# A change to a kernel

A Trainium2 kernel in raw Bass. Each change is traced through the code before it is run; then its result is given, and at the end why.

## The inputs

From the reference program:

~~~python
kernel_name = 'mk_macaron_d1_jaxref_r8_55cd96'
~~~

The reference program's inputs, by name, type and shape:

~~~text
L0_attn_x: float32 [8, 512, 128]
L0_attn_w_qkv: float32 [3072, 128]
L0_attn_w_fproj: float32 [64, 32]
L0_attn_b_fproj: float32 [64]
L0_attn_w_out: float32 [128, 1024]
L0_attn_b_out: float32 [128]
L0_ffn_gate_w: float32 [8, 128]
L0_ffn_we_gate: float32 [8, 128, 128]
L0_ffn_we_up: float32 [8, 128, 128]
L0_ffn_we_down: float32 [8, 128, 128]
L0_ffn_ws_gate: float32 [256, 128]
L0_ffn_ws_up: float32 [256, 128]
L0_ffn_ws_down: float32 [128, 256]
~~~

## The kernel

This version passes the check below. Parts that the changes do not touch are left out, as marked.

~~~python
from contextlib import ExitStack
import concourse.bass as bass
from concourse import mybir
F32 = mybir.dt.float32
F32R = mybir.dt.float32r
BF16 = mybir.dt.bfloat16
I32 = mybir.dt.int32
ALU = mybir.AluOpType
ACT = mybir.ActivationFunctionType
AX = mybir.AxisListType
P = 128
B, T, D = 8, 512, 128
TT = T // P
HEADS, DH = 16, 64
INNER = HEADS * DH
PAIRS = HEADS // 2
# ... lines 17 to 19 left out
CAPACITY = -(-5 * B * T * TOPK // (4 * E))
# ... lines 21 to 30 left out
CHUNKS = B // CB
# ... lines 32 to 48 left out
def ffn_units():
    shared, routed = range(NSH), range(NSH, GROUPS)
    first = [(b, g) for gs in (shared, routed) for b in range(CB) for g in gs]
    return first + [(b, g) for b in range(CB, B) for g in range(GROUPS)]
# ... lines 53 to 67 left out
def macaron(nc, x, w_gate_up, w_down, gate_t, w_qk, w_v, w_out, b_out, fproj, bproj,
            rope, fourier, consts, consts_b, codes, rows, out):
    with ExitStack() as ctx:
# ... lines 71 to 74 left out
        x_tok = sb("x_tok", [P, B, TT, D])
# ... lines 76 to 80 left out
        qk_hi = sb("qk_hi", [P, PAIRS, QK, P], F32R)
        qk_lo = sb("qk_lo", [P, PAIRS, QK, P], F32R)
        v_hi = sb("v_hi", [P, INNER], F32R)
        v_lo = sb("v_lo", [P, INNER], F32R)
        wo = sb("wo", [P, PAIRS, D])
# ... lines 86 to 108 left out
        st_qk = work[:, 0:PAIRS * QK * P].rearrange("p (a b n) -> p a b n", a=PAIRS, b=QK)
# ... lines 110 to 120 left out
        comb_w = sb("comb_w", [P, B * TT, E])
# ... lines 122 to 129 left out
        shifted, exps, probs, others, equal = (routing(n) for n in range(5))
        chosen = route_room[:, 5 * CT * E:7 * CT * E].rearrange("p (w t e) -> p w t e", w=TOPK, e=E)
        neg_max = sb("neg_max", [P, 2, P])
        own_rows = sb("own_rows", [P, TT])
        shift = sb("shift", [P, 2, T], F32R)
# ... lines 135 to 140 left out
        den_d = nc.dram_tensor("den_d", (B * PAIRS, 4, T // 2), F32).ap()
        rec_d = nc.dram_tensor("rec_d", (B * PAIRS, 2, T), F32).ap()
# ... lines 143 to 150 left out
        banks = ctx.enter_context(nc.psum_tensor("banks", [P, 8, T], F32))
        bank = [banks[:, i, :] for i in range(8)]
# ... lines 153 to 160 left out
        def setup_sync(sp):
# ... lines 162 to 172 left out
            for b in range(CB, B):
# ... lines 174 to 177 left out
            sp.dma_start(own_rows[:], rows).then_inc(in_att, 16)
        def attention_weights(sp):
            sp.dma_start(work[:, 0:PAIRS * QK * P], w_qk).then_inc(in_att, 16)
            sp.dma_start(st_v, w_v).then_inc(in_att, 16)
        def setup_act(act):
            act.wait_ge(in_first, 32)
            act.wait_ge(consts_ready, 5)
            for n in range(2 * CB):
                first = n // 2 * 2 * E
                ins = nc.scalar.activation(gate_hl[:, n, first:first + E], gate_w[:], ACT.Copy)
# ... lines 188 to 195 left out
        def gate_up_high(act, n):
            act.wait_ge(in_ffn, 16)
            nc.scalar.activation(gate_up_part(gu_hi[:].rearrange("p g n -> p (g n)"), n), gate_up_part(st_gu, n),
                                 ACT.Copy).then_inc(w_hi_ready, 1)
# ... lines 200 to 264 left out
        def ffn(tag, last, share_d, follow=None):
            s = {n: sem(f"{tag}_{n}") for n in (
                "normed", "xn_ready", "xn_first", "xt_ps", "x_hi_ready", "x_lo_ready", "logits_t", "logits_copied", "logits", "shifted", "exps", "masks", "pos",
# ... lines 268 to 271 left out
            XT, LP = bank[6], bank[7]
# ... lines 273 to 291 left out
            def at_least(eng, sem_, n):
                if n > 0:
                    eng.wait_ge(sem_, n)
# ... lines 295 to 303 left out
            def turned_at(i):
                return next((b for b in range(B) if DOWN_AT[last_of(b)] + 1 == i), None)
            def hid(i):
                return hid_first[i % len(hid_first)] if i < WINDOW else hid_later[i % len(hid_later)]
            def used_by(i):
                return max((n for n in range(i) if hid(n) is hid(i)), default=-1)
# ... lines 310 to 322 left out
            def pe(pe, ahead=None):
                def front(b):
                    if last and b == CB:
                        pe.wait_ge(att["den_copied"], att["ys"])
# ... lines 327 to 330 left out
                    if b >= CB:
                        pe.wait_ge(s["x_lo_ready"], b)
# ... lines 333 to 336 left out
                def logits_t(c):
                    pe.wait_ge(s["x_lo_ready"], CB * (c + 1))
# ... lines 339 to 366 left out
                def gate_up(i):
                    b, g = UNITS[i]
                    pe.wait_ge(s["x_lo_ready"], b + 1)
# ... lines 370 to 388 left out
                def transpose_y(b):
                    pe.wait_ge(s["y_copied"], b + 1)
                    pe.wait_ge(s["x_lo_ready"], fronts_before(b))
                    pe.wait_ge(s["logits_copied"], logits_before(b))
                    at_least(pe, s["x_done"], b)
                    if last and b == 0:
                        pe.wait_ge(att["y_done"], att["ys"])
# ... lines 396 to 400 left out
                def period(i):
# ... lines 402 to 404 left out
                    if turned_at(i) is not None:
                        transpose_y(turned_at(i))
                    if batch_at(i, FRONT_AT) is not None:
# ... lines 408 to 452 left out
            def fronts_before(b):
                return CB + sum(1 for i in range(DOWN_AT[last_of(b)] + 1) if batch_at(i, FRONT_AT) is not None)
            def logits_before(b):
                return 1 + sum(1 for i in range(DOWN_AT[last_of(b)] + 1) if chunk(i)[0] < CHUNKS and chunk(i)[1] == LOGITS_AT)
            def turns_before(b):
                at = next((i for i in range(N) if batch_at(i, FRONT_AT) == b), -1)
                return sum(1 for i in range(at + 1) if turned_at(i) is not None)
            def act(act, ahead=None):
                def tokens(b):
                    c = b // CB
                    if last and b == 0:
                        act.wait_ge(att["xt_ps"], B)
                    act.wait_ge(s["normed"], c + 1)
                    at_least(act, s["xt_ps"], b - 1)
                    for t in range(TT):
                        n = b % CB * TT + t
                        ins = nc.scalar.activation(xn2[b % CB][:, t, :], x_tok[:, b, t, :], ACT.Identity,
                                                   scale=rs_c[:, n:n + 1], bias=shift_c[:, n:n + 1])
                    ins.then_inc(s["xn_ready"], 1)
                def odd_tokens():
                    act.wait_ge(s["normed"], 1)
                    for t in range(TT):
                        n = TT + t
                        ins = nc.scalar.activation(xn2[1][:, t, :], x_tok[:, 1, t, :], ACT.Identity,
                                                   scale=rs_c[:, n:n + 1], bias=shift_c[:, n:n + 1])
                    ins.then_inc(s["xn_first"], 1)
                def x_high(b):
                    act.wait_ge(s["xt_ps"], b + 1)
                    nc.scalar.activation(xh(b), front_ps(b)[:], ACT.Copy).then_inc(s["x_hi_ready"], 1)
                def copy_logits(c):
                    act.wait_ge(s["logits_t"], c + 1)
                    at_least(act, s["logits"], c)
                    nc.scalar.activation(log_t[0:GATE_ROWS], logits_bank(c)[0:GATE_ROWS], ACT.Copy).then_inc(s["logits_copied"], 1)
# ... lines 486 to 488 left out
                def copy_shares(c):
# ... lines 490 to 492 left out
                    nc.scalar.activation(comb_rows, rows_ps(c), ACT.Copy).then_inc(s["rows_ready"], 1)
# ... lines 494 to 497 left out
                def copy_y(b):
                    act.wait_ge(s["down"], last_of(b) + 1)
                    at_least(act, s["yt_ps"], b)
                    nc.scalar.activation(y_f, Y[b % 2][:], ACT.Copy, scale=0.5).then_inc(s["y_copied"], 1)
                def period(i):
# ... lines 503 to 507 left out
                    if batch_at(i, FRONT_AT) is not None:
                        x_high(batch_at(i, FRONT_AT))
                    if batch_at(i, TOKENS_AT) is not None:
# ... lines 511 to 521 left out
                    if turned_at(i + 1) is not None:
# ... lines 523 to 548 left out
            def dve(dve, ahead=None):
# ... lines 550 to 565 left out
                def route(n, c):
# ... lines 567 to 586 left out
                    elif n == 6:
                        routed.mark(tt(probs, exps, per_e(rest), ALU.mult))
                    elif n in (7, 13):
                        routed.mark(reduce(best[:, n // 13], probs if n == 7 else others, AX.X, ALU.max))
                    elif n in (8, 14):
                        routed.mark(tt(equal, probs if n == 8 else others, per_e(best[:, n // 14]), ALU.is_equal))
# ... lines 593 to 598 left out
                    elif n == 12:
                        routed.mark(stt(others, chosen[:, 0], -4.0, probs, ALU.mult, ALU.add))
# ... lines 601 to 603 left out
                    elif n == 19:
                        dve.wait_ge(s["masks"], c + 1)
                        routed.mark(tt(others, probs, mask_b[:], ALU.mult))
# ... lines 607 to 619 left out
                def x_low(b):
                    dve.wait_ge(s["x_hi_ready"], b + 1)
                    tt(xl(b), front_ps(b)[:], xh(b), ALU.subtract).then_inc(s["x_lo_ready"], 1)
# ... lines 623 to 633 left out
                def residual(b):
                    dve.wait_ge(s["yt_ps"], b + 1)
                    xb = x_tok[:, b].rearrange("p t d -> p (t d)")
                    tt(xb, XT[:], xb, ALU.add).then_inc(s["x_done"], 1)
                def period(i):
# ... lines 639 to 643 left out
                    if turned_at(i) is not None:
                        residual(turned_at(i))
                    for n in first_route.get(i, ()):
                        route(n, 0)
                    if batch_at(i, FRONT_AT) is not None:
# ... lines 649 to 672 left out
                elif ahead == "low":
# ... lines 674 to 680 left out
                if not last:
# ... lines 682 to 688 left out
                    dve.wait_ge(in_x, 16 * (B - CB))
# ... lines 690 to 708 left out
            def sync(sp):
# ... lines 710 to 720 left out
                        of = share_d[c, b % CB, :, HALF_E * h:HALF_E * (h + 1), :].unsqueeze(0)
                        sp.dma_start(share[b % 2][:, h], of.broadcast_to([P, TT, HALF_E, P]))\
                          .then_inc(in_share[b % 2][h], 16)
                def store(b):
                    sp.wait_ge(s["x_done"], b + 1)
                    sp.dma_start(out[b].rearrange("(t p) d -> p t d", p=P), x_tok[:, b]).then_inc(stored, 16)
                for c in range(CHUNKS):
                    share_out(c)
                    if last and c == 0:
                        sp.wait_ge(att["den_ps"], att["ys"])
                        att["sync"](sp, True)
                    for b in range(CB * c, CB * (c + 1)):
                        share_in(b)
                        if last and b >= 3:
                            store(b - 3)
                    if not last and c == 1:
                        sp.wait_ge(s["down"], WINDOW)
                        attention_weights(sp)
                if last:
                    for b in range(B - 3, B):
                        store(b)
                    sp.wait_ge(stored, 16 * B)
            return dict(tensor=pe, scalar=act, vector=dve, gpsimd=pool, sync=sync, x_done=s["x_done"], s=s, units=N)
        def attention():
            s = {n: sem(f"att_{n}") for n in (
                "xn_ready", "xt_ps", "x_hi_ready", "x_lo_ready", "k_ps", "qk_ps", "roped",
                "turned", "with_fourier", "k_sum", "q_sum", "k_high", "q_high", "low", "v_ps", "v_ready",
                "max_ps", "maxes", "shift_ps", "shift_ready", "scores", "probs", "o_ps", "o_copied",
                "den_ps", "den_copied", "den_out", "den_in", "rec_ready", "rec_out", "o_ready",
                "y_ps", "y_done", "bias_added", "early_roped", "norms", "last_applied", "late_sum", "early_sum", "early_norm")}
            rec_in = (sem("att_rec_in0"), sem("att_rec_in1"))
            SA, SB, M2 = (banks[:, i:i + 2, :] for i in (0, 2, 4))
            S = (SB, SA, SB, SA)
            O, W, OW = bank[6], bank[7], banks[:, 6:8, :]
            M = (M2, OW, M2, OW)
            KQ, MT, XT = SA, SB[:, 0, 0:P], SB[:, 1, :]
            OWN = (slice(0, DH), slice(DH, P))
            Q, K = 0, 1
            N = B * PAIRS
            HALF = T // 2
            W_ALL = 3 + PAIRS + 2
            PERIODS = range(0, N)
            QK_FROM, V_FROM = -40, -14
            EARLY_NORM_AT = {-15: range(0, 4), -14: range(4, 7), -13: range(7, 10), -12: range(10, 13), -11: range(13, 16)}
            EARLY_FRONT_AT = -9
            EARLY_PART_AT = {-8: (0, K), -7: (0, Q), -5: (1, K), -4: (1, Q), 9: (2, K), 10: (2, Q)}
            EARLY_MAXIMA_AT, EARLY_TURN_AT, EARLY_VALUES_AT = (4, 5, 6, 7), 8, (11, 12, 13)
            EARLY_HIGH_AT = {-1: (0, K), 1: (0, Q), 9: (1, K), 10: (1, Q)}
            STATS_AT = {-6: range(0, 5), -3: range(5, 10), -2: range(10, 15), -1: range(15, 20)}
            SMALL_AT = {0: (1, 2), 1: (3, 4), 2: (5, 6), 11: range(7, 11), 12: range(11, LN_STAGES)}
            END_STATS_AT = {5: range(0, 4), 6: range(4, 8)}
            END_AT = {p: (n,) for n, p in enumerate([p for p in range(7, 28) if p % PAIRS != 4], 1) if n < LN_STAGES}
            def at_least(eng, sem_, n):
                if n > 0:
                    eng.wait_ge(sem_, n)
            ORDER = (2, 3, 0, 1)
            def own_bank(g):
# ... lines 778 to 783 stand in the diff
                return 0 <= g < N
            def value_tile(p):
                n = p + 3
                return (n // (2 * TT), n // TT % 2, n % TT) if 0 <= n < B * 2 * TT else None
            def front_at(p):
                return (p + 4) // PAIRS if (p + 4) % PAIRS == 0 and 1 <= (p + 4) // PAIRS < B else None
            def qk_high(act, b):
                act.wait_ge(in_att, 16 * 6)
                pair = bass.ds(b, 1)
                nc.scalar.activation(qk_hi[:, pair], st_qk[:, pair], ACT.Copy).then_inc(w_hi_ready, 1)
            def qk_low(dve, b):
                dve.wait_ge(w_hi_ready, b + 4)
                pair = bass.ds(b, 1)
                nc.vector.tensor_tensor(qk_lo[:, pair], st_qk[:, pair], qk_hi[:, pair],
                                        ALU.subtract).then_inc(w_lo_ready, 1)
            def sets(g):
                return (g + 1) % SETS
            def early_pe(pe, k):
                if k == EARLY_FRONT_AT:
                    pe.wait_ge(s["early_norm"], 1)
                    pe.wait_ge(ffn1["s"]["rows_ready"], CHUNKS)
                    front(0, W)
                if k in EARLY_PART_AT:
                    g, part = EARLY_PART_AT[k]
                    pe.wait_ge(w_lo_ready, 4 + g)
                    pe.wait_ge(s["x_lo_ready"], 1)
                    if part == K:
                        at_least(pe, s["roped"], g)
                        at_least(pe, s["shift_ready"], g - 1)
                    else:
                        pe.wait_ge(s["early_roped"], g + 1)
                    project(g, part, W).then_inc(s["k_ps" if part == K else "qk_ps"], 1)
                if k in EARLY_MAXIMA_AT:
                    qt = EARLY_MAXIMA_AT.index(k)
                    if qt == 0:
                        pe.wait_ge(s["k_high"], 1)
                        pe.wait_ge(s["q_high"], 1)
                        pe.wait_ge(s["roped"], 2)
                        pe.wait_ge(ffn1["x_done"], B - 1)
                    at_least(pe, s["maxes"], qt)
                    maxima_products(0, qt, banks[:, 6:8, :])
                if k == EARLY_TURN_AT:
                    pe.wait_ge(s["maxes"], TT)
                    nc.tensor.transpose(W[:, 0:P], neg_max[:, 0, :], ident[:]).then_inc(s["shift_ps"], 1)
                if k in EARLY_VALUES_AT:
                    n = EARLY_VALUES_AT.index(k)
                    if n == 0:
                        pe.wait_ge(w_lo_ready, W_ALL)
                        pe.wait_ge(s["roped"], 3)
                    at_least(pe, s["v_ready"], n)
                    value_products(n - len(EARLY_VALUES_AT))
            first_norm = sem("att_first_norm")
            norm_count = Steps(None, first_norm)
            def early_norm(dve, n):
                norm_count.eng = dve
                last = norm_stage(norm_count, n, lambda t: x_tok[:, 0, t, :])
                if last is not None:
                    last.then_inc(s["early_norm"], 1)
            def early_act(act, k):
                if k >= QK_FROM and (k - QK_FROM) % 4 == 0 and (k - QK_FROM) // 4 < PAIRS:
                    qk_high(act, (k - QK_FROM) // 4)
                if k - V_FROM in (0, 1):
                    cols = slice((k - V_FROM) * T, (k - V_FROM + 1) * T)
                    nc.scalar.activation(v_hi[:, cols], st_v[:, cols], ACT.Copy).then_inc(w_hi_ready, 1)
                if k == EARLY_FRONT_AT:
                    act.wait_ge(s["xt_ps"], 1)
                    nc.scalar.activation(x2_hi[:, 0], W, ACT.Copy).then_inc(s["x_hi_ready"], 1)
# ... lines 851 to 855 left out
            def high(act, g, part):
                act.wait_ge(s["k_sum" if part == K else "q_sum"], g + 1)
                nc.scalar.activation(qk_h[:, sets(g), part], turn[:, g % 2, part], ACT.Copy)\
                  .then_inc(s["k_high" if part == K else "q_high"], 1)
            def copy_values(act, p):
                b, half, t = value_tile(p)
                act.wait_ge(s["v_ps"], p + 4)
                at_least(act, s["o_ps"], (b - 1) * PAIRS + (half + 1) * TT)
                nc.scalar.activation(v_all[:, t, half * T:(half + 1) * T], W, ACT.Copy).then_inc(s["v_ready"], 1)
            def maxima_products(g, qt, to):
                for h in range(2):
                    ins = nc.tensor.matmul(to[:, h, :], qk_h[OWN[h], sets(g), Q, qt * P:(qt + 1) * P],
                                           qk_h[OWN[h], sets(g), K, :], start=True, stop=True)
                ins.then_inc(s["max_ps"], 1)
            def value_products(p):
                b, half, t = value_tile(p)
# ... lines 872 to 875 left out
            def maxima_of(g, qt, of):
                return nc.vector.tensor_reduce(neg_max[:, g % 2, qt::DH], of, AX.X, ALU.max, negate=True)
            def spread(g, of):
                return nc.vector.tensor_tensor(shift[:, g % 2, :].rearrange("p (t q) -> p t q", t=TT),
                                               of.unsqueeze(1).broadcast_to([P, TT, P]),
                                               own_rows[:].unsqueeze(2).broadcast_to([P, TT, P]), ALU.mult)
# ... lines 882 to 885 left out
                if n < LN_STAGES - 1:
                    norm_small(steps, n, size)
                else:
                    steps.wait()
                    nc.vector.scalar_tensor_tensor(shift_of[:], mean_of[:], -1.0, rs_of[:], ALU.mult,
                                                   ALU.mult).then_inc(s["norms"], 1)
            def early_dve(dve, k):
                steps.eng = dve
                if k >= QK_FROM and (k - QK_FROM) % 4 == 0 and (k - QK_FROM) // 4 < PAIRS:
                    qk_low(dve, (k - QK_FROM) // 4)
                if k - V_FROM in (0, 1):
                    cols = slice((k - V_FROM) * T, (k - V_FROM + 1) * T)
                    dve.wait_ge(w_hi_ready, 4 + PAIRS + k - V_FROM)
                    nc.vector.tensor_tensor(v_lo[:, cols], st_v[:, cols], v_hi[:, cols],
                                            ALU.subtract).then_inc(w_lo_ready, 1)
                for n in EARLY_NORM_AT.get(k, ()):
                    if n == 0:
                        dve.wait_ge(ffn1["x_done"], 1)
                    early_norm(dve, n)
                if k == EARLY_FRONT_AT:
                    x_low(dve, 0, W)
                if k in EARLY_PART_AT:
                    g, part = EARLY_PART_AT[k]
                    dve.wait_ge(s["k_ps" if part == K else "qk_ps"], g + 1)
                    at_least(dve, s["turned"], 64 * g)
                    at_least(dve, s["low"], g - 1)
                    nc.vector.tensor_tensor(turn[:, g % 2, part], W, rope_t[:, 0, :], ALU.mult)
                    nc.vector.tensor_tensor(side[:, part], W, rope_t[:, 1, :], ALU.mult)\
                      .then_inc(s["early_roped" if part == K else "roped"], 1)
                if k in EARLY_MAXIMA_AT:
                    qt = EARLY_MAXIMA_AT.index(k)
                    dve.wait_ge(s["max_ps"], qt + 1)
                    maxima_of(0, qt, banks[:, 6:8, :]).then_inc(s["maxes"], 1)
                if k == EARLY_TURN_AT:
                    dve.wait_ge(s["shift_ps"], 1)
                    spread(0, W[:, 0:P]).then_inc(s["shift_ready"], 1)
                for n in STATS_AT.get(k, ()):
                    if n % TT == 0:
                        dve.wait_ge(ffn1["x_done"], 2 + n // TT)
                    statistics(dve, n, stats_all, 1)
                for n in SMALL_AT.get(k, ()):
                    small_step(n, LATER, mean_all, rs_all, shift_all)
            def early_pool(pool_, k):
                pool(pool_, k)
            def front(b, to):
                for t in range(TT):
                    ins = nc.tensor.transpose(to[:, t * P:(t + 1) * P], xn[:, t, :], ident[:])
                ins.then_inc(s["xt_ps"], 1)
            def project(g, part, to):
                x = g // PAIRS % 2
                for n, (w, a) in enumerate(((qk_hi, x2_hi), (qk_lo, x2_hi), (qk_hi, x2_lo))):
                    ins = nc.tensor.matmul(to, w[:, g % PAIRS, part, :], a[:, x], start=(n == 0), stop=(n == 2))
                return ins
            def x_low(dve, b, of):
                dve.wait_ge(s["x_hi_ready"], b + 1)
                nc.vector.tensor_tensor(x2_lo[:, b % 2], of, x2_hi[:, b % 2],
# ... lines 942 to 968 stand in the diff
                    pe.wait_ge(s["maxes"], (g + 1) * TT)
                    at_least(pe, s["probs"], p * TT + 1)
                    nc.tensor.transpose(MT, neg_max[:, g % 2, :], ident[:]).then_inc(s["shift_ps"], 1)
# ... lines 972 to 997 stand in the diff
                                               start=False, stop=True)
# ... lines 999 to 1012 stand in the diff
                                               pt[:, g % 2, kt, h * T:(h + 1) * T], start=(kt == ORDER[0]), stop=(kt == ORDER[-1]))
                    if kt == ORDER[1]:
                        ins.then_inc(s["last_applied"], 1)
                    if kt == ORDER[-1]:
                        ins.then_inc(s["o_ps"], 1)
                def denominators(g, p):
# ... lines 1019 to 1026 stand in the diff
                            for a in range(2):
                                c, first = 32 * (2 * h + a), h * T + a * HALF
                                ins = nc.tensor.matmul(den_bank(g)[c:c + 32, 0:HALF], ones_f[:],
                                                       pt[:, g % 2, kt, first:first + HALF], start=(kt == 2), stop=(kt == 3))
# ... lines 1031 to 1038 stand in the diff
                    ins.then_inc(s["y_ps"], 1)
                def period(p):
                    new, nxt, last = p + 3, p + 1, p - 1
                    if exists(nxt):
                        maxima(nxt, 0)
                    if exists(last):
                        scores(last, 2)
                    if exists(nxt):
                        maxima(nxt, 1)
                    if exists(last):
                        scores(last, 3)
                    else:
                        scores(p, 0)
                    if exists(nxt):
                        maxima(nxt, 2)
                    if exists(last):
                        scores(p, 0)
                    else:
                        scores(p, 1)
                    if exists(nxt):
                        maxima(nxt, 3)
                    if exists(last):
                        scores(p, 1)
                    if exists(last):
                        for kt in ORDER:
# ... lines 1064 to 1069 stand in the diff
                        ffn2["tensor"](pe, "logits")
                    if front_at(p) is not None:
                        pe.wait_ge(s["xn_ready"], front_at(p))
                        at_least(pe, s["probs"], p * TT + 1)
# ... lines 1074 to 1081 stand in the diff
                        pe.wait_ge(s["o_copied"], p)
                        pe.wait_ge(s["den_copied"], p - 1)
                        ffn2["tensor"](pe, "fronts")
                if tail is None:
                    pe.wait_ge(ffn1["x_done"], B)
                    for p in PERIODS:
                        period(p)
                    scores(N - 1, 2)
                    scores(N - 1, 3)
                    denominators(N - 2, N - 1)
                    ffn2["tensor"](pe, "turn")
                    for kt in ORDER:
                        apply_v(N - 1, kt)
                elif tail == 0:
                    project_out(N - 4, N)
                elif tail == 1:
                    denominators(N - 1, N)
                elif tail == 3:
                    project_out(N - 3, N)
                elif tail == 5:
                    project_out(N - 2, N)
                elif tail == 10:
                    project_out(N - 1, N)
            def act(act, tail=None):
                def x_high(b):
                    act.wait_ge(s["xt_ps"], b + 1)
                    nc.scalar.activation(x2_hi[:, b % 2], XT, ACT.Copy).then_inc(s["x_hi_ready"], 1)
                def exponentials(g, kt):
                    act.wait_ge(s["scores"], g * TT + kt + 1)
                    if kt == 0:
                        at_least(act, s["early_sum"], g - 1)
                    if kt == 2:
                        at_least(act, s["den_ps"], g - 1)
                    nc.scalar.activation(pt[:, g % 2, kt, :], S[kt].rearrange("p h q -> p (h q)"),
                                         ACT.Exp, scale=QSCALE).then_inc(s["probs"], 1)
                def normalise_tokens(b):
                    late = b - 1 - LATER // TT
                    act.wait_ge(s["norms"], 1 + (late >= 0))
                    act.wait_ge(s["xt_ps"], b)
                    rs_of, shift_of = (rs_end, shift_end) if late >= 0 else (rs_all, shift_all)
                    for t in range(TT):
                        n = (late if late >= 0 else b - 1) * TT + t
# ... lines 1124 to 1129 stand in the diff
                    nc.scalar.activation(o_raw[:, g % 3], o_bank(g), ACT.Copy).then_inc(s["o_copied"], 1)
                def copy_den(g):
                    act.wait_ge(s["den_ps"], g + 1)
                    at_least(act, s["den_out"], 16 * g)
                    nc.scalar.activation(den_rows[:, 0:HALF], den_bank(g)[:, 0:HALF], ACT.Copy).then_inc(s["den_copied"], 1)
                    act.wait_ge(s["den_copied"], g + 1)
                    act.dma_start(den_d[g], den_rows[0:P:32, 0:HALF]).then_inc(s["den_out"], 16)
                def period(p):
                    ahead, last = p + 2, p - 1
                    if exists(last):
                        exponentials(last, 2)
                        exponentials(last, 3)
                    if exists(p):
                        exponentials(p, 0)
                        exponentials(p, 1)
                    if exists(ahead):
                        high(act, ahead, K)
                        high(act, ahead, Q)
                    if exists(last):
                        copy_o(last)
                    if exists(p - 2):
                        copy_den(p - 2)
                    if p == JOIN_LOGITS_AT:
                        ffn2["scalar"](act, "logits")
                    if p == JOIN_TOKENS_AT:
                        ffn2["scalar"](act, "tokens")
                    if p == JOIN_FRONTS_AT:
# ... lines 1157 to 1162 stand in the diff
                        normalise_tokens(front_at(p + 1))
                if tail is None:
                    for p in PERIODS:
                        period(p)
                    exponentials(N - 1, 2)
                    exponentials(N - 1, 3)
                    copy_den(N - 2)
                    ffn2["scalar"](act, "exps")
                    copy_o(N - 1)
                elif tail == 1:
                    copy_den(N - 1)
            def dve(dve, tail=None):
                def rope(g):
                    at_least(dve, s["low"], g - 1)
                    dve.wait_ge(s["turned"], 64 * g)
                    for part, done in ((K, s["k_ps"]), (Q, s["qk_ps"])):
                        dve.wait_ge(done, g + 1)
                        nc.vector.tensor_tensor(turn[:, g % 2, part], KQ[:, part, :], rope_t[:, 0, :], ALU.mult)
                        ins = nc.vector.tensor_tensor(side[:, part], KQ[:, part, :], rope_t[:, 1, :], ALU.mult)
                    ins.then_inc(s["roped"], 1)
                def maxima(g, qt):
                    dve.wait_ge(s["max_ps"], g * TT + qt + 1)
# ... lines 1185 to 1194 stand in the diff
                    nc.vector.reciprocal(rec_c[:, g % 2], den_c[:]).then_inc(s["rec_ready"], 1)
                def late_sum(g):
                    dve.wait_ge(s["last_applied"], g + 1)
                    nc.vector.tensor_tensor(pt[:, g % 2, 2, :], pt[:, g % 2, 2, :], pt[:, g % 2, 3, :],
                                            ALU.add).then_inc(s["late_sum"], 1)
                def residual(g):
                    dve.wait_ge(s["y_ps"], g + 1)
                    dve.wait_ge(s["bias_added"], g // PAIRS + 1)
                    at_least(dve, s["y_done"], g)
                    xb = x_tok[:, g // PAIRS].rearrange("p t d -> p (t d)")
                    nc.vector.tensor_tensor(xb, O, xb, ALU.add).then_inc(s["y_done"], 1)
                def end_norm(p):
                    for t in END_STATS_AT.get(p, ()):
                        statistics(dve, t, stats_c, B - CB)
                    for n in END_AT.get(p, ()):
                        if n == LN_STAGES - 1:
                            steps.wait()
                            steps.mark(nc.vector.tensor_copy(rs_end[:], rs_c[:]))
                        small_step(n, CT, mean_c, rs_c, shift_end)
                def period(p):
                    new, nxt = p + 3, p + 1
                    if exists(nxt):
                        for qt in range(TT):
                            maxima(nxt, qt)
                    if exists(p - 3):
                        reciprocals(p - 3)
                    end_norm(p)
                    if p in JOIN_STATS_AT or p in JOIN_NORM_AT:
# ... lines 1223 to 1238 stand in the diff
                        period(p)
                    ffn2["vector"](dve, "logits")
                    late_sum(N - 1)
                    ffn2["vector"](dve, "experts")
                    reciprocals(N - 3)
                    reciprocals(N - 2)
                    ffn2["vector"](dve, "masks")
                elif tail == 1:
                    residual(N - 4)
                elif tail == 4:
                    residual(N - 3)
                    reciprocals(N - 1)
                elif tail == 6:
                    residual(N - 2)
                elif tail == 11:
                    residual(N - 1)
            def pool(pool, early=None):
                def fourier_part(g, part, roped, n):
                    pool.wait_ge(roped, g + 1)
                    nc.gpsimd.tensor_tensor(turn[:, g % 2, part], turn[:, g % 2, part], fenc[:],
                                            ALU.add).then_inc(s["with_fourier"], 1)
                def turned_part(g, part, done, n):
                    pool.wait_ge(s["turned"], 64 * (g + 1))
                    pool.wait_ge(s["with_fourier"], 2 * g + n)
                    nc.gpsimd.tensor_tensor(turn[:, g % 2, part], turn[:, g % 2, part], side_turned[:, part],
                                            ALU.add).then_inc(done, 1)
                def low(g, part, high):
                    pool.wait_ge(high, g + 1)
                    return nc.gpsimd.tensor_tensor(qk_l[:, sets(g), part], turn[:, g % 2, part], qk_h[:, sets(g), part],
                                                   ALU.subtract)
                def early_sum(g):
                    pool.wait_ge(s["o_ps"], g + 1)
                    pool.wait_ge(s["late_sum"], g + 1)
                    nc.gpsimd.tensor_tensor(pt[:, g % 2, 3, :], pt[:, g % 2, 0, :], pt[:, g % 2, 1, :],
                                            ALU.add).then_inc(s["early_sum"], 1)
                def normalise(g):
                    pool.wait_ge(rec_in[g % 2], 32 * (g // 2 + 1))
                    pool.wait_ge(s["o_copied"], g + 1)
                    at_least(pool, s["y_ps"], g - 1)
                    nc.gpsimd.tensor_tensor(o_t[:, g % 2], o_raw[:, g % 3], rec_all[:, g % 2],
                                            ALU.mult).then_inc(s["o_ready"], 1)
                def bias(b):
                    if b:
                        pool.wait_ge(s["xn_ready"], b)
                    else:
                        pool.wait_ge(ffn1["x_done"], B)
                    nc.gpsimd.tensor_tensor(x_tok[:, b], x_tok[:, b], bo[:].unsqueeze(1).broadcast_to([P, TT, D]),
                                            ALU.add).then_inc(s["bias_added"], 1)
                def period(p):
                    new, ahead = p + 3, p + 2
                    if exists(p) and p % PAIRS == 1:
                        bias(p // PAIRS)
                    if exists(p - 4):
                        normalise(p - 4)
                    if exists(ahead):
                        turned_part(ahead, K, s["k_sum"], 1)
                        turned_part(ahead, Q, s["q_sum"], 2)
                    if exists(p - 1):
                        early_sum(p - 1)
                    if exists(ahead):
                        low(ahead, K, s["k_high"])
                        low(ahead, Q, s["q_high"]).then_inc(s["low"], 1)
                    if exists(new):
                        fourier_part(new, K, s["roped"], 1)
                        fourier_part(new, Q, s["roped"], 2)
                if early is not None:
# ... lines 1305 to 1307 left out
                    elif early == -4:
                        fourier_part(0, Q, s["roped"], 2)
                    elif early == -2:
                        turned_part(0, K, s["k_sum"], 1)
                    elif early == 0:
                        turned_part(0, Q, s["q_sum"], 2)
                        low(0, K, s["k_high"])
                    elif early == 1:
                        low(0, Q, s["q_high"]).then_inc(s["low"], 1)
                    elif early == 4:
                        fourier_part(1, K, s["early_roped"], 1)
                    elif early == 6:
                        fourier_part(1, Q, s["roped"], 2)
# ... lines 1321 to 1325 left out
                low(1, K, s["k_high"])
                low(1, Q, s["q_high"]).then_inc(s["low"], 1)
                fourier_part(2, K, s["early_roped"], 1)
                fourier_part(2, Q, s["roped"], 2)
# ... lines 1330 to 1336 left out
            def sync(sp, tail=False):
                half = DH // 2
                def turn_partitions(g):
                    sp.wait_ge(s["roped"], g + 1)
# ... lines 1341 to 1366 left out
                for p in PERIODS:
                    if exists(p - 3):
# ... lines 1369 to 1371 left out
                    if exists(p + 3):
# ... lines 1373 to 1378 left out
            return dict(tensor=pe, scalar=act, vector=dve, gpsimd=pool, sync=sync, y_done=s["y_done"], ys=N,
                        xt_ps=s["xt_ps"], den_ps=s["den_ps"], den_copied=s["den_copied"], xn_ready=s["xn_ready"],
# ... lines 1381 to 1412 left out
def kernel(L0_attn_x, L0_attn_w_qkv, L0_attn_w_fproj, L0_attn_b_fproj, L0_attn_w_out, L0_attn_b_out,
# ... lines 1414 to 1423 left out
    qk = wqkv[0:QK].reshape(QK, PAIRS, P, D).transpose(3, 1, 0, 2)
# ... lines 1425 to 1441 left out
    before = np.triu(np.ones((P, P), np.float32), 1)
# ... lines 1443 to 1445 left out
    arrays = {
# ... lines 1447 to 1452 left out
        "w_out": a(L0_attn_w_out).reshape(D, PAIRS, P).transpose(2, 1, 0).reshape(P, -1),
# ... lines 1454 to 1469 left out
    out = nc.dram_tensor("out", (B, T, D), F32, kind="ExternalOutput").ap()
# ... lines 1471 to 1473 left out
~~~

## The check

Each version is built for the chip and then run in the instruction-level simulator with its race detector on. The run must end, and the outputs must be finite and agree with the reference within bounds. A version can fail by a data race, a semaphore race, a deadlock, NaN or inf, wrong values, a read of memory that it has not written, or a refusal by the build. The simulator fills memory that was never written with NaN and refuses most reads of bytes that still belong to an earlier tile.

## Change 1, to the kernel above

~~~diff
--- before.py
+++ after.py
@@ -778,6 +778,8 @@
                 return g < N - 2
             def o_bank(g):
                 return bank[4] if own_bank(g) else O
+            def steady(p):
+                return TT + 1 <= p < N - 3
             def den_bank(g):
                 return bank[5] if own_bank(g + 1) else W
             def exists(g):
@@ -942,27 +944,30 @@
                                         ALU.subtract).then_inc(s["x_lo_ready"], 1)
             def pe(pe, tail=None):
                 def values(p):
-                    pe.wait_ge(s["x_lo_ready"], value_tile(p)[0] + 1)
-                    at_least(pe, s["v_ready"], p + 3)
+                    if not steady(p):
+                        pe.wait_ge(s["x_lo_ready"], value_tile(p)[0] + 1)
+                        at_least(pe, s["v_ready"], p + 3)
                     value_products(p)
                 def project_both(g, p):
-                    pe.wait_ge(s["x_lo_ready"], g // PAIRS + 1)
-                    pe.wait_ge(s["roped"], g)
+                    if g % PAIRS == 0 or not steady(p):
+                        pe.wait_ge(s["x_lo_ready"], g // PAIRS + 1)
+                    if not steady(p):
+                        pe.wait_ge(s["roped"], g)
                     at_least(pe, s["probs"], p * TT + 2)
                     project(g, K, KQ[:, K, :]).then_inc(s["k_ps"], 1)
                     project(g, Q, KQ[:, Q, :]).then_inc(s["qk_ps"], 1)
                 def maxima(g, qt):
-                    if qt == 0:
+                    if qt == 0 and not steady(g - 1):
                         pe.wait_ge(s["k_high"], g + 1)
                         pe.wait_ge(s["q_high"], g + 1)
                     if qt == 1:
                         pe.wait_ge(s["v_ready"], min(g + 2, B * 2 * TT))
-                        at_least(pe, s["den_copied"], g - 3)
                         at_least(pe, s["y_done"], g - 5)
-                    else:
+                    elif qt > 0 or not steady(g - 1):
                         pe.wait_ge(s["maxes"], g * TT + (0, 0, 1, 2)[qt])
                     if qt == 0:
-                        at_least(pe, s["o_copied"], g - 2)
+                        if not steady(g - 1):
+                            at_least(pe, s["o_copied"], g - 2)
                         at_least(pe, s["den_copied"], g - 3)
                     maxima_products(g, qt, M[qt])
                 def turn_maxima(g, p):
@@ -972,26 +977,29 @@
                 def scores(g, kt):
                     n = g * TT + kt
                     if kt == 0:
-                        pe.wait_ge(s["low"], g + 1)
+                        if not steady(g):
+                            pe.wait_ge(s["low"], g + 1)
                         at_least(pe, s["probs"], n - 1)
                     if kt == 0 and g == 0:
                         pe.wait_ge(s["shift_ready"], 1)
                     if kt == 1:
                         at_least(pe, s["probs"], n - 1)
-                        pe.wait_ge(s["roped"], min(g + 3, N))
+                        if not steady(g):
+                            pe.wait_ge(s["roped"], min(g + 3, N))
                     if kt == 2:
+                        pe.wait_ge(s["shift_ready"], min(g + 2, N))
+                        if front_at(g) is not None or not steady(g + 1):
+                            pe.wait_ge(s["x_lo_ready"], min((g + 4) // PAIRS + 1, B))
+                    if kt == 3:
+                        pe.wait_ge(s["roped"], min(g + 4, N))
+                    if kt >= 2 and not steady(g + 1):
                         pe.wait_ge(s["probs"], n - 1)
-                        pe.wait_ge(s["shift_ready"], min(g + 2, N))
-                        pe.wait_ge(s["x_lo_ready"], min((g + 4) // PAIRS + 1, B))
-                    if kt == 3:
-                        pe.wait_ge(s["probs"], n - 1)
-                        pe.wait_ge(s["roped"], min(g + 4, N))
                     keys = slice(kt * P, (kt + 1) * P)
                     for i, (k, q) in enumerate(((qk_h, qk_h), (qk_h, qk_l), (qk_l, qk_h))):
                         for h in range(2):
                             nc.tensor.matmul(S[kt][:, h, :], k[OWN[h], sets(g), K, keys],
                                              q[OWN[h], sets(g), Q, :], start=(i == 0), stop=False)
-                    if kt == 0:
+                    if kt == 0 and not steady(g):
                         pe.wait_ge(s["shift_ready"], g + 1)
                     for h in range(2):
                         ins = nc.tensor.matmul(S[kt][:, h, :], ones_r[OWN[h], :], shift[OWN[h], g % 2, :],
@@ -999,14 +1007,16 @@
                     ins.then_inc(s["scores"], 1)
                 def apply_v(g, kt):
                     if kt == ORDER[0]:
-                        pe.wait_ge(s["probs"], (g + 1) * TT)
-                        pe.wait_ge(s["v_ready"], min(g + TT, B * 2 * TT))
+                        if not steady(g + 1):
+                            pe.wait_ge(s["probs"], (g + 1) * TT)
+                            pe.wait_ge(s["v_ready"], min(g + TT, B * 2 * TT))
                         if own_bank(g):
                             pe.wait_ge(s["maxes"], min((g + 2) * TT + 3, N * TT))
                         else:
                             pe.wait_ge(s["maxes"], min((g + 3) * TT, N * TT))
                             pe.wait_ge(s["y_done"], g - 3)
-                        at_least(pe, s["o_copied"], g)
+                        if not steady(g + 1):
+                            at_least(pe, s["o_copied"], g)
                     for h in range(2):
                         n = 2 * (g % PAIRS) + h
                         ins = nc.tensor.matmul(o_bank(g)[OWN[h], :], v_all[:, kt, n * DH:(n + 1) * DH],
@@ -1019,8 +1029,9 @@
                     if den_bank(g) is W:
                         pe.wait_ge(s["v_ready"], B * 2 * TT)
                         pe.wait_ge(s["maxes"], N * TT)
-                    at_least(pe, s["den_copied"], g)
-                    pe.wait_ge(s["late_sum"], g + 1)
+                    if not steady(p):
+                        at_least(pe, s["den_copied"], g)
+                        pe.wait_ge(s["late_sum"], g + 1)
                     pe.wait_ge(s["early_sum"], g + 1)
                     for kt in (2, 3):
                         for h in range(2):
@@ -1031,8 +1042,10 @@
                     ins.then_inc(s["den_ps"], 1)
                 def project_out(g, p):
                     pe.wait_ge(s["o_ready"], g + 1)
-                    pe.wait_ge(s["o_copied"], min(p, N))
-                    at_least(pe, s["y_done"], g)
+                    if not steady(p):
+                        pe.wait_ge(s["maxes"], min((p + 2) * TT, N * TT))
+                        pe.wait_ge(s["o_copied"], min(p, N))
+                        at_least(pe, s["y_done"], g)
                     for t in range(TT):
                         ins = nc.tensor.matmul(O[:, t * P:(t + 1) * P], o_t[:, g % 2, t * P:(t + 1) * P],
                                                wo[:, g % PAIRS, :], start=True, stop=True)
@@ -1064,6 +1077,8 @@
                             apply_v(last, kt)
                     if exists(p - 2):
                         denominators(p - 2, p)
+                    if exists(p - 4):
+                        project_out(p - 4, p)
                     if exists(nxt):
                         turn_maxima(nxt, p)
                     if p == JOIN_LOGITS_AT:
@@ -1074,8 +1089,6 @@
                         front(front_at(p), XT)
                     if exists(new) and new > 0:
                         project_both(new, p)
-                    if exists(p - 4):
-                        project_out(p - 4, p)
                     if value_tile(p):
                         values(p)
                     if p == JOIN_FRONTS_AT:
@@ -1124,6 +1137,12 @@
                         ins = nc.scalar.activation(xn[:, t, :], x_tok[:, b, t, :], ACT.Identity,
                                                    scale=rs_of[:, n:n + 1], bias=shift_of[:, n:n + 1])
                     ins.then_inc(s["xn_ready"], 1)
+                def spread_maxima(g):
+                    act.wait_ge(s["shift_ps"], g + 1)
+                    at_least(act, s["scores"], (g - 1) * TT)
+                    for t in range(TT):
+                        ins = nc.scalar.activation(shift[:, g % 2, t * P:(t + 1) * P], MT, ACT.Copy, scale=own_rows[:, t:t + 1])
+                    ins.then_inc(s["shift_ready"], 1)
                 def copy_o(g):
                     act.wait_ge(s["o_ps"], g + 1)
                     at_least(act, s["o_ready"], g - 2)
@@ -1157,6 +1176,8 @@
                         ffn2["scalar"](act, "high")
                     if front_at(p) is not None:
                         x_high(front_at(p))
+                    if exists(p + 1):
+                        spread_maxima(p + 1)
                     if value_tile(p):
                         copy_values(act, p)
                     if front_at(p + 1) is not None:
@@ -1185,10 +1206,6 @@
                     if qt == 0:
                         at_least(dve, s["shift_ps"], g - 1)
                     maxima_of(g, qt, M[qt]).then_inc(s["maxes"], 1)
-                def spread_maxima(g):
-                    dve.wait_ge(s["shift_ps"], g + 1)
-                    at_least(dve, s["scores"], (g - 1) * TT)
-                    spread(g, MT).then_inc(s["shift_ready"], 1)
                 def reciprocals(g):
                     dve.wait_ge(s["den_in"], 16 * (g + 1))
                     at_least(dve, s["rec_out"], 16 * (g - 1))
@@ -1223,16 +1240,14 @@
                         ffn2["vector"](dve, p)
                     if exists(p - 1):
                         late_sum(p - 1)
-                    if exists(nxt):
-                        spread_maxima(nxt)
+                    if exists(p - 4):
+                        residual(p - 4)
                     if p == JOIN_FRONTS_AT:
                         ffn2["vector"](dve, "low")
                     if front_at(p) is not None:
                         x_low(dve, front_at(p), XT)
                     if exists(new) and new > 0:
                         rope(new)
-                    if exists(p - 4):
-                        residual(p - 4)
                 if tail is None:
                     dve.wait_ge(ffn1["x_done"], B)
                     for p in PERIODS:
~~~

### Trace

1. The diff, in order.
 - `steady(p)` is new: `TT + 1 <= p < N - 3`, so 5..60 (N = 64).
 - `values`, `project_both`: waits on `x_lo_ready`, `v_ready`, `roped` dropped when steady, except that `project_both` keeps `x_lo_ready` where `g % PAIRS == 0`. Banks 7 and 0-1.
 - `maxima`: waits on `k_high`, `q_high`, `maxes`, `o_copied` thinned. M2 is banks 4-5, OW is banks 6-7.
 - `scores`: waits on `low`, `roped`, `x_lo_ready`, `probs`, `shift_ready` thinned. SB is banks 2-3, SA is 0-1.
 - `apply_v` (bank 4), `denominators` (bank 5): waits on `probs`, `v_ready`, `o_copied`, `den_copied`, `late_sum` thinned.
 - `project_out` (bank 6): keeps `o_ready`; `maxes`, `o_copied`, `y_done` only when not steady. It moves ahead of `turn_maxima`.
 - ACT gains `spread_maxima`, four activations writing `shift`; DVE loses it, and DVE `residual` moves earlier.

2. ACT spread. `MT` is bank 2, columns 0:128. For each t, `shift[:, g % 2, t * P:(t + 1) * P]` gets `MT` times `own_rows[:, t:t + 1]`, the product formed by `spread`. ScalarE may read PSUM, write SBUF and take a per-partition scale. Is `own_rows` loaded? ACT earlier ran `act.wait_ge(in_att, 16 * 6)` in `qk_high`; the complete list of DMAs on `in_att` is left out, but `own_rows` is issued in setup before the attention weights. Is slot g%2 free? `at_least(act, s["scores"], (g - 1) * TT)` shows that all scores of g-2 are finished. The next PE write to bank 2 is `scores(p, 2)`, in period p+1, after `shift_ready >= p + 2`. Closed.

3. Spread order. In period p, PE issues the turn, then the front; ACT does `x_high(front)`, then the spread. Neither front nor `x_high` needs this spread. `scores(p-1,2)` in PE period p waits `shift_ready >= p+1`, raised in ACT period p-1. No cycle. The steady `scores(p,0)` follows that wait, so its dropped `shift_ready` is covered.

4. `maxima(p+1,0)` at p=10, g=11. Dropped: `k_high >= 12`, `q_high >= 12`, `maxes >= 44`, `o_copied >= 9`. Kept: `den_copied >= 8`, which is `copy_den(7)`, run in ACT period 9 after `high(11, K)`, `high(11, Q)` and `copy_o(8)`. ScalarE is strict FIFO, so these are covered. `turn_maxima(10)` in period 9 waited `maxes >= 44`. For qt=1, `v_ready >= 13` and `y_done >= 6` remain. Closed.

5. `scores`, period 10. For `scores(9,2)`, dropped `probs >= 37`: period 9's turn waited `p * TT + 1 = 37`. For `scores(9,3)`, dropped `probs >= 38`: `project_both` in period 9 waited 38. `scores(9,3)` keeps `roped >= 13`; `rope(12)` itself waited `low >= 11`, covering `low` for `scores(10,0)`. That same wait covers `roped >= 13` for `scores(10,1)`. The first steady case p=5 likewise has `scores(4,3)` waiting `roped >= 8`, and `rope(7)` waited `low >= 6`. Closed.

6. `x_lo_ready`. Front b falls at p=8b-4, for example p=4 for b=1. In period 5, `scores(4,2)` has `front_at(4)` = 1 and waits `x_lo_ready >= 2`, before `project_both(8)` and before `values(5)`, whose tile is b=1. For b=2, `front_at(12)` gives the wait in period 13. Closed, bank 3 included.

7. `apply_v(9)` in period 10: dropped `probs >= 40` is met by `scores(10,1)`, which waits n-1=40. Dropped `v_ready >= 13` is met by `maxima(11,1)`. Dropped `o_copied >= 9` follows from step 4. Its own wait is `maxes >= min((g + 2) * TT + 3, ...)` = 47. Counting from 1, `maxima(11,0..3)` bring `maxes` to 45, 46, 47 and 48. So 47 proves qt=0..2 read; bank 4 belongs to M2 (qt 0 and 2), which suffices here. It says nothing about the qt=3 read.

8. `denominators(8)` in period 10: `early_sum >= 9` remains, and pool's `early_sum(8)` waited `late_sum >= 9`. `den_copied >= 8` came from step 4. Bank 5 was last read as M2, covered by 47. Closed.

9. `project_out(6, 10)` now comes directly after that. It writes all 512 columns of `O = bank[6]`. Two earlier readers of bank 6 matter.
 - DVE `residual(5)`: `y_done >= 6` was waited by `maxima(11,1)`. Closed.
 - DVE `maxima_of(11, 3, M[3])`, with M[3] = OW = banks 6 and 7. Its end is `maxes >= 48`. Is 48 established before `project_out`? The wait `pe.wait_ge(s["maxes"], min((p + 2) * TT, N * TT))` would be exactly 48, but sits under `if not steady(p)`, and p=10 is steady. `turn_maxima(11)` waits `(g + 1) * TT` = 48, but is now after it.

10. Could another wait carry 48 indirectly?
 - `o_ready >= 7` is pool's `normalise(6)`, first heavy work in pool period 10. It needs `rec_in` for g=6, `o_copied >= 7` and `y_ps >= 5`. The reciprocal of 6 is in DVE period 9, before `maxima(11, *)` in period 10.
 - Pool order before it ends with `fourier_part(12)`, needing `roped >= 13`, again DVE period 9.
 - `early_sum >= 9` rests on `late_sum(8)`, DVE period 9.
 - `probs >= 40`, `den_copied >= 8`, `v_ready >= 13` and `shift_ready >= 11` all come from ACT, whose causes are earlier than the qt=3 read.
 - The lines of `sync` that send the reciprocal are left out; the printed dependencies supply no period-10 DVE event through them.
 Nothing orders the qt=3 read with the bank 6 write. The intervening PE matmuls make time pass, but that is not a semaphore order. The Trainium skill's PSUM page makes a TensorE write with a VectorE read in the same bank and quadrant a collision that must be semaphore-guarded.

11. First trip. Period 4 is not steady: the new wait gives `maxes >= 24`, safe for `maxima(5,3)`. Period 5 is steady: `apply_v(4)` waits `(4+2)*4+3 = 27`, `project_out(1,5)` needs only `o_ready >= 2`, and `maxima(6,3)` completes at 28. The gap opens at p=5 and recurs through p=60. Periods 61-63 and the tails have the guard again.

12. Remaining places. `values(10)` writes bank 7 after the turn's 48, with `v_ready >= 13` from `maxima(11,1)`: closed. `project_both(13)` needs `roped >= 13`, from step 5. Early `residual` on DVE waits `y_ps` and `bias_added`; PE's moved `project_out` supplies the former without needing this period's rope. No deadlock cycle is seen.

13. Weighing: the moved spread and most removed waits are covered through other engines. One is not: bank 6, written by `project_out(1,5)` while DVE may still reduce `M[3]` for group 6, with `maxes` known only to 27 of 28. Values would probably stay right in simulated time, so the race report is the expected first failure.

Verdict before the run: it fails with a data race (chance of passing: 5 in 100).

### Result

The version failed with a data race.

~~~text
PsumBankConflict: PSUM bank conflict (core 0): PE WRITE(banks) and the earlier DVE READ(banks) both use PSUM bank 6, partitions 0-31, and nothing orders them: the earlier instruction is DVE instruction #494 and engine PE is only synchronized with DVE instructions through #493.
Prior Instruction I-4926 : DVE TensorReduce wait:S[att_max_ps]>=28 out=[dt.float32@neg_max_set+3:[[256, 128], [64, 2]]] in=[dt.float32@banks_set+3072:[[4096, 128], [512, 2], [1, 512]]] op=AluOpType.max axis=AxisListType.X negate=True  update:S[att_maxes]++1
Current Instruction I-8936 :  PE Matmult wait:S[att_o_ready]>=2 out=[dt.float32@banks_set+3072:[[4096, 128], [1, 128]]] in=[dt.float32@wo_set+128:[[1024, 128], [1, 128]], dt.float32@o_t_set+512:[[1024, 128], [1, 128]]] start_tensor_calc=True stop_tensor_calc=True tile_size=(128, 128) tile_position=(0, 0) 
~~~

## Trying a fix

Steps 9 and 11 found this: DVE `wait:S[att_max_ps]>=28` is `maxima_of(6, 3, M[3])`, PE `wait:S[att_o_ready]>=2` is `project_out(1, 5)`, and bank 6 lacks `maxes >= 28`. The wait must hold in steady periods too; in `project_out` it guards exactly the moved write.

~~~diff
--- before.py
+++ after.py
@@ -1043,6 +1043,6 @@
                 def project_out(g, p):
                     pe.wait_ge(s["o_ready"], g + 1)
+                    pe.wait_ge(s["maxes"], min((p + 2) * TT, N * TT))
                     if not steady(p):
-                        pe.wait_ge(s["maxes"], min((p + 2) * TT, N * TT))
                         pe.wait_ge(s["o_copied"], min(p, N))
                         at_least(pe, s["y_done"], g)
~~~

`project_out(1, 5)` now waits for `maxes >= 28`, which only the read of `M[3]` for group 6 completes, and every steady period gains the same guard. The products feeding those four reductions are issued earlier in the same PE period, and DVE reaches them before `residual`, so no cycle appears. The remaining risk is a second fault behind this one, in the other thinned waits or at the join with `ffn2`, whose lines are partly left out. Chance of passing: 85 in 100.

The patched version passed the check.

The pass confirms the race is gone and that the added wait closes no cycle, which the left-out `ffn2` lines kept open; the patched version was not run on a chip. The patch cures the fault by awaiting the reader's own increment. It gives up only the overlap of `project_out(p - 4, p)` with the last reduction of group p + 1, which was the fault. The other thinned waits stay.

## Why change 1 failed

In the original kernel `project_out(p - 4, p)` ran after `turn_maxima(nxt, p)`, and the turn's `pe.wait_ge(s["maxes"], (g + 1) * TT)` protected it.

The deciding rule comes from the Trainium skill's PSUM page: a TensorE write and a VectorE read of one bank and quadrant need an order. If they overlap on a chip, that page gives `PSUM_COLLISION` and mostly wrong read data. Whether they would overlap is not run.

The trace in hindsight. Step 9 decided it, step 10 looked for an indirect order, and step 11 named the first period in which the gap opens. Step 2 rested partly on the left-out list of DMAs on `in_att`, and step 10 on the left-out lines of `sync`. The result settles the doubt of step 10: no route through `sync` or another engine orders the pair. Step 13's remark that values would probably stay right is not run. Step 13 named no second fault, and the patched version showed none in the check.

To carry over. When a PSUM write is moved ahead of another operation on the same engine, list the waits that operation supplied, and check that the waits before the write's new place, directly or through another engine, still order it after every earlier access that another engine makes to the same bank and quadrant.
